# A change to a kernel

A Trainium2 kernel in raw Bass. Each change is traced through the code before it is run; then its result is given, and at the end why.

## The kernel

This version passes the check below. Parts that the changes do not touch are left out, as marked.

~~~python
from contextlib import ExitStack, contextmanager
import numpy as np
import concourse.bass as bass
from concourse import mybir
F32 = mybir.dt.float32
F16 = mybir.dt.float16
BF16 = mybir.dt.bfloat16
I32 = mybir.dt.int32
U16 = mybir.dt.uint16
ALU = mybir.AluOpType
ACT = mybir.ActivationFunctionType
AX = mybir.AxisListType
P = 128
# ... lines 14 to 114 left out
def gnn_program(nc, t_in, out):
    with ExitStack() as ctx:
        def sb(name, shape, dt):
            return ctx.enter_context(nc.sbuf_tensor(name, shape, dt))
        def sem(name):
            return ctx.enter_context(nc.semaphore(name))
# ... lines 121 to 134 left out
        identb = sb("identb", [P, P], BF16)
# ... lines 136 to 155 left out
        ps = ctx.enter_context(nc.psum_tensor("ps", [P, 8 * 512], F32))
        def bank(b, n=512, at=0):
            return ps[:, b * 512 + at:b * 512 + at + n]
        def carve(region, at, n, dt=F32):
# ... lines 160 to 198 left out
        oh_hi = [take(WROW // 2, BF16) for _ in range(OH * WCH + 1)]
        after_slots, space[0] = space[0], 16648 - 3272
        src_i, dst_i, typ_i, win_i, tile_i = (take(NCH, I32) for _ in range(5))
        dstc, winc = (take(3 * EC, I32).rearrange("p (a e) -> p a e", a=3) for _ in range(2))
        cmin, cmax, cid, cidm, cidp = (take(4)[:, 0:3] for _ in range(5))
# ... lines 204 to 225 left out
        def mask_out(n):
# ... lines 227 to 229 left out
            i = sum(q != TOTAL for q, _ in MASKS[0:n])
# ... lines 231 to 342 left out
        s_const, e_in, s_in, s_chunkin = sem("s_const"), sem("e_in"), sem("s_in"), sem("s_chunkin")
# ... lines 344 to 358 left out
        o2_copied = sem("o2_copied")
# ... lines 360 to 428 left out
        def sums_at(c, t, h):
            b, at = (2 + 3 * (h % 2) + t // 2 if t < T - SHARED else (t - (T - SHARED)) // 2), t % 2 * 256
            return ps[:, b * 512 + at:b * 512 + at + 1 + c.width]
# ... lines 432 to 442 left out
        def _(sp):
# ... lines 444 to 472 left out
            for n, (r, t) in enumerate(MASKS):
                sp.wait_ge(nm_copied, n + 1)
                row = (r + 1) % 4 * T + t
                at, _, landed = mask_out(n)
# ... lines 477 to 646 left out
                        if g:
                            sp.wait_ge(f_sum, 2 * g)
                        for q in range(2):
                            t = g + q * TH
                            sp.dma_start(xb[q], x1_d[t * P:(t + 1) * P, :]).then_inc(f_x, 16)
                    def out_rows(g):
                        for q in range(2):
                            t = g + q * TH
                            rn = P if t < T - 1 else LAST
                            sp.wait_ge(f_done, 2 * g + q + 1)
                            sp.dma_start(out[t * P:t * P + rn, :], o_tile[q][0:rn, :]).then_inc(f_out, 16)
                    for g in range(TH):
                        for m in range(STEPS_D):
                            h_load(g * STEPS_D + m)
                            if g == 0 and m == 1:
                                pq_rows_d(ci, s, 1)
                            if g == 0 and m == H_SLOTS:
                                for i in range(BLOCKS):
                                    sp.wait_ge(*d_blk_out[i].at(16 * ring_share(ROUNDS, i, BLOCKS)))
                                pq_rows_d(ci, s, 2)
                            if m == OUT_AT:
                                if g:
                                    out_rows(g - 1)
                                x1_load(g)
                    out_rows(TH - 1)
                    sp.wait_ge(f_out, 16 * T)
            layer(0, A, 0)
            end_phase(sp, 1)
            layer(1, B, 2)
            layer(2, C, 3)
            end_phase(sp, 4)
            layer(3, DD, 5)
        @block.gpsimd
        def _(pool):
            def then(ins):
                pool_n[0] += 1
                ins.then_inc(s_const, 1)
                return pool_n[0]
            pool_n = [0]
            then(nc.gpsimd.memset(identf[:, :], 0.0))
            then(nc.gpsimd.memset(identb[:, :], 0.0))
            pool.wait_ge(s_const, 2)
            then(nc.gpsimd.affine_select(out=identf[:, :], in_=identf[:, :], compare_op=ALU.not_equal, fill=1.0,
                                         base=0, pattern=[[-1, P]], channel_multiplier=1))
            then(nc.gpsimd.affine_select(out=identb[:, :], in_=identb[:, :], compare_op=ALU.not_equal, fill=1.0,
                                         base=0, pattern=[[-1, P]], channel_multiplier=1))
            then(nc.gpsimd.memset(epsc[:, :], EPS_LN))
            imp = dict(allow_small_or_imprecise_dtypes=True)
            then(nc.gpsimd.iota(iota_lo, [[1, P]], base=0, channel_multiplier=0, **imp))
            then(nc.gpsimd.iota(iota_hi, [[1, WROW]], base=0, channel_multiplier=0, **imp))
            then(nc.gpsimd.iota(winoff[:, :], [[WKEY, NW]], base=0, channel_multiplier=0, **imp))
            then(nc.gpsimd.iota(iota_w, [[1, NW]], base=0, channel_multiplier=0, **imp))
            then(nc.gpsimd.iota(cid, [[P, 3]], base=0, channel_multiplier=1, **imp))
            then(nc.gpsimd.memset(scale2[:, :], 1.0 / D))
            pool.wait_ge(s_const, 11)
            for g in range(3):
                then(nc.gpsimd.memset(scale2[32 * g:32 * g + 1, :], 1.0))
            assert pool_n[0] == 14
            pool.wait_ge(stats_done, T)
            nc.gpsimd.memset(xT[:, :, N:NP], 0.0).then_inc(xt_a_zero, 1)
            pool.wait_ge(*sems[A].proj_mm.at(2 * T))
            for i, (c, r, h) in enumerate(WT_HALVES):
                if i >= 3:
                    pool.wait_ge(v_done, i - 2)
                pool.dma_start(wt_half[i], t_in["wt_" + c.name][r].rearrange("(f p) d -> p f d", p=P)
                               [:, :, h * (D // 2):(h + 1) * (D // 2)]).then_inc(wt_in[i % 3], 16)
            end_phase(pool, 0)
            pool.wait_ge(u_in, 16 * 2)
            for j in range(DT):
                w_ = wu_half[j // 3][:, j, j % 3 * P:(j % 3 + 1) * P]
                last = nc.gpsimd.tensor_tensor(w_, w_, identf[:, :], ALU.add)
            last.then_inc(u_diag, 1)
            end_phase(pool, 1)
            nc.gpsimd.memset(b2ext[0:K2, :], 1.0)
            nc.gpsimd.memset(wub[0:K2, :, :], 0.0).then_inc(wub_cleared, 1)
            pool.wait_ge(wub_cleared, 1)
            nc.gpsimd.memset(wub[0:1, :, D:D + 1], 1.0).then_inc(wub_zero, 1)
            for k in range(2, 5):
                end_phase(pool, k)
        @block.tensor
# ... lines 727 to 732 stand in the diff
                    last = nc.tensor.transpose(ps[0:NW, (4 + s_) * 512 + a * P:(4 + s_) * 512 + (a + 1) * P],
                                               act_w[:, s_, a, :], identf[:, :])
            last.then_inc(bnd_turned, 1)
            pe.wait_ge(bnd_ready, 2)
            for i in range(2):
# ... lines 738 to 743 stand in the diff
                pe.wait_ge(wt_b_in, 16)
                for f in range(8):
                    for h in range(2):
                        last = mm(ps[0:96, 7 * 512 + (f * 2 + h) * 2:7 * 512 + (f * 2 + h) * 2 + 2],
                                  wt_b[:, h * D + f * 96:h * D + (f + 1) * 96], al2[:, h, :], start=True, stop=True)
                last.then_inc(vb_done, 1)
            def joined(g):
                j, p = g // 2, g % 2
                if g == 0:
                    pe.wait_ge(wt_a_in, 16)
                    pe.wait_ge(rhs_ready, 1)
                if g >= 2:
                    pe.wait_ge(m_copied, g - 1)
                for h in range(2):
                    for q in range(2):
                        f = (2 * p + h) * 2 + q
                        last = mm(bank(3 + p, RHS, h * RHS), wt_a[:, f * D + j * P:f * D + (j + 1) * P],
                                  rhs[:, f, :], start=(q == 0), stop=(q == 1))
                last.then_inc(m_done, 1)
            def norm_rows():
                pe.wait_ge(m_copied, 2 * DT)
                for p in range(2):
                    for j in range(DT):
                        g = 32 * (j % 3)
                        last = mm(ps[g:g + 32, (5 + p) * 512:(5 + p) * 512 + A_COLS[p]], cols[:, 2 * j:2 * j + 32], wg[p][:, j, :],
                                  start=(j < 3), stop=(j >= 3), tile_position=(0, g), skip_group_check=True)
                last.then_inc(rows2_mm, 1)
            def own_row(i):
                return groups_sel[:, i:i + 1].broadcast_to([96, P])
            def mean_spread():
                pe.wait_ge(rows2_copied, 2)
                for p in range(2):
                    last = mm(bank(3 + p, A_COLS[p]), own_row(1), rows2[:, p * A_COLS[0]:p * A_COLS[0] + A_COLS[p]],
                              start=True, stop=True)
                last.then_inc(mean_mm, 1)
            def bias_spread():
                for f in range(8):
                    mm(bank(7, HA), b1col[:, f:f + 1].broadcast_to([96, P]), rhs[:, f, 0:HA], start=(f == 0), stop=False)
                for h in range(4):
                    at = h // 2 * A_COLS[0] + h % 2 * HA
                    last = mm(bank(7, HA), own_row(0), rows2[:, at:at + HA], start=False, stop=(h == 3))
                for q in range(2):
                    at = 2 * HA + q * A.RH
                    last = mm(bank(7, A.RH, 256), own_row(0), rows2[:, at:at + A.RH], start=(q == 0), stop=(q == 1))
                last.then_inc(crow_mm, 1)
            def m_unit(i):
                if i == 0:
                    scores_of_b()
                elif i <= 2 * DT:
                    joined(i - 1)
                else:
                    (norm_rows, mean_spread, bias_spread)[i - 2 * DT - 1]()
            def turn_a_rows():
                pe.wait_ge(sa_done, 1)
                pe.wait_ge(m_centred, 2)
                for t in range(T):
                    if t == 8:
                        last.then_inc(sa_t, 1)
                        pe.wait_ge(crow_saved, 1)
                    o = 3 * 512 + t * P if t < 8 else 7 * 512 + (t - 8) * P
                    last = nc.tensor.transpose(ps[0:A.RH, o:o + P], sd[:, t, 0:A.RH], identf[:, :])
                last.then_inc(sa_t, 1)
            def g_unit(n):
                p, t = n // T, n % T
                if n == S_ROWS_AT:
                    turn_a_rows()
                if n == 0:
                    pe.wait_ge(xt_a_in, 16 * DT)
                    pe.wait_ge(xt_a_zero, 1)
                    pe.wait_ge(rows2_copied, 2)
                if t == 0:
                    pe.wait_ge(m_centred, p + 1)
                if n >= 2:
                    pe.wait_ge(*s.proj_ev.at(n - 1))
                for j in range(DT):
                    last = mm(bank(5 + n % 2, A_COLS[p]), xT[:, j, t * P:(t + 1) * P], wg[p][:, j, :],
                              start=(j == 0), stop=(j == DT - 1))
                last.then_inc(s.proj_mm.sem, 1)
            pe.sem_inc(oh_used, OH)
            pe.sem_inc(extra_used, 1)
            def window(w, u, banks, slots):
                pe.wait_ge(win_saved, w + (BANKS - banks + 1))
                pe.wait_ge(lo_ready, w + 1)
                pe.wait_ge(oh_ready, w + 1)
                for q in range(WCH):
                    last = edge_product(u % banks, u % slots * WCH + q, q == 0)
                last.then_inc(oh_used, 1)
            def edge_product(b, slot, start):
                return mm(bank(b, WROW), oh_lo[slot][0:EC, :], oh_hi[slot][0:EC, :],
                          start=start, stop=False, skip_group_check=True)
            pe.wait_ge(keys_ready, 1)
            extras = pe.value_load(tab[0:1, NW:NW + 1], min_val=0, max_val=MAXG)
            with pe.If(extras < 1):
                for w in range(NW):
                    window(w, w, BANKS_USED, OH)
                    for i in spread(w, M_WINDOWS, M_UNITS):
                        m_unit(i)
                    for n in spread(w, G_WINDOWS, 2 * T):
                        g_unit(n)
            with pe.Else():
                with pe.Fori(0, NW // SLOW) as it:
                    for u in range(SLOW):
                        w = it * SLOW + u
                        window(w, u, SLOW, SLOW)
                        e0 = pe.value_load(tab[0:1, bass.ds(w, 1)], min_val=0, max_val=MAXG)
                        e1 = pe.value_load(tab[0:1, bass.ds(w + 1, 1)], min_val=0, max_val=MAXG)
                        with pe.If(e0 < e1):
                            with pe.Fori(e0, e1) as e:
                                pe.wait_ge(extra_ready, e + 1)
                                edge_product(u, OH * WCH, False).then_inc(extra_used, 1)
                for i in range(M_UNITS):
                    m_unit(i)
                for n in range(2 * T):
                    g_unit(n)
            def score_rows(i):
                c, r, h = WT_HALVES[i]
                pe.wait_ge(wt_in[i % 3], 16 * (i // 3 + 1))
                if i:
                    pe.wait_ge(v_copied, i)
                for f in range(DT):
                    g = 32 * (f % 3)
                    last = mm(ps[g:g + 32, 7 * 512:7 * 512 + D // 2], vector_group(c, f), wt_half[i][:, f, :],
                              start=(f < 3), stop=(f >= 3), tile_position=(0, g), skip_group_check=True)
                last.then_inc(v_done, 1)
            def score_columns(i):
                n2 = 2 * WT_HALVES[i][0].heads
                pe.wait_ge(v_copied, i + 1)
                for j in range(DT // 2):
                    last = mm(bank(0, n2, v_cols(i, j)), v_rows[i % 2][0:96, j * P:(j + 1) * P], groups_sel[:, 0:n2],
                              start=True, stop=True, skip_group_check=True)
                last.then_inc(v_turned, 1)
            pe.wait_ge(*s.proj_ev.at(2 * T))
            pe.wait_ge(sa_c, 2)
            pe.wait_ge(win_saved, BANKS + NW)
            for n in range(4 * T):
                pe.wait_ge(nm_ready, n + 1)
                if n >= 2:
                    pe.wait_ge(nm_copied, n - 1)
                at = (3 + n % 2 * 2) * 512
                o = ps[:, at:at + NP // 2].bitcast(BF16)
# ... lines 884 to 889 stand in the diff
                    score_rows(n // 3)
            score_columns(11)
            pe.wait_ge(nm_copied, 4 * T)
            pe.wait_ge(pq_ready, 1)
            def turn_pair(c, p):
                n_ = 4 * c.R
                for t in range(T):
                    last = nc.tensor.transpose(ps[0:n_, 5 * 512 + t * P:5 * 512 + (t + 1) * P], pq[:, t, n_ * p:n_ * (p + 1)], identf[:, :])
                last.then_inc(pq_t, 1)
            turn_pair(A, 0)
            end_phase(pe, 0)
            def u_half(g, part):
                t, q = g // 2, g % 2
                if q == 0 and part == 0:
                    pe.wait_ge(xt_in[t % U_RING], 16 * (t // U_RING + 1))
                if g >= 2 * U_EARLY and part == 0:
                    pe.wait_ge(u_ev, g - 1)
                for j in range(part * DT // 2, (part + 1) * DT // 2):
                    last = mm(bank(u_bank(g), 384), xt_tile[t % U_RING][:, j, :], wu_half[q][:, j, :],
                              start=(j == 0), stop=(j == DT - 1), skip_group_check=True)
                if part:
                    last.then_inc(u_mm, 1)
            def u_group(g):
                u_half(g, 0)
                u_half(g, 1)
            def bias_product(h):
                if h == 0:
                    pe.wait_ge(wub_in, 16 * 4)
                    pe.wait_ge(u_ev, U_EARLY)
                else:
                    pe.wait_ge(wub_ready, 1)
                for q in range(2):
                    last = mm(ps[0:1, (3 + q) * 512:(3 + q) * 512 + 384], b2ext[0:K2, h:h + 1],
                              wub[0:K2, h, q * 384:(q + 1) * 384], start=True, stop=True)
                last.then_inc(b2_mm, 1)
            def b_attention(s):
                pe.wait_ge(wub_ready, 2)
                for i in range(B.heads * T):
                    u, k = i // T, i % T
                    pe.wait_ge(*s.p_ready.at(i + 1))
                    for a in range(0, NP, 512):
                        b = min(a + 512, NP)
                        last = mm(ps[0:K2, u * 3 * 512 + a:u * 3 * 512 + b], h2[:, k, u * K2:(u + 1) * K2],
                                  xe_b[i % XE_B][:, a:b], start=(k == 0), stop=(k == T - 1))
                    last.then_inc(s.p_used.sem, 1)
                    if i in U_AFTER_STEP:
                        u_half(*U_AFTER_STEP[i])
            def project_d(ci, s):
                def turn(e):
                    pe.wait_ge(elu_done, e + 1)
                    if e:
                        pe.wait_ge(*s.xt_done.at(e))
                    t = TILES_D[e]
                    for j in range(DT):
                        last = nc.tensor.transpose(ps[:, 6 * 512 + j * P:6 * 512 + (j + 1) * P], featv[:, t, j * P:(j + 1) * P], identf[:, :])
                    last.then_inc(s.turned.sem, 1)
                def product(q, name):
                    u, p = q // TH, q % TH
                    low, high = slice(p * P, (p + 1) * P), slice((p + TH) * P, (p + TH + 1) * P)
                    b11, t1, b21, b22 = (raw[u % 2][:, k, c, :, :] for k in range(2) for c in range(2))
                    t2, t3, t4 = wsum
                    x_bank, y_bank, z_bank = (3 * (q % 2) + i for i in range(3))
                    ext = u == 0 and name in ("P1", "P2", "P5", "P4")
                    if name == "P1":
                        at, left, right, start = x_bank, xT[:, 0:3, low], b11, True
                        if p == 0:
                            pe.wait_ge(*s.w_in[u % 2].at(64 * (u // 2 + 1)))
                        if u == 0:
                            pe.wait_ge(v_in, ci - 1)
                            pe.wait_ge(*s.xt_done.at(2 * p + 1))
                        if q >= 2:
                            pe.wait_ge(d_c21, q - 1)
                            pe.wait_ge(d_c12, q - 1)
                    elif name == "P2":
                        at, left, right, start = y_bank, xT[:, 3:6, low], b21, True
                        if q >= 2:
                            pe.wait_ge(d_c11, q - 1)
                    elif name == "P5":
                        at, left, right, start = z_bank, xs[0][:, :, low], t1, True
                        if u == 0:
                            pe.wait_ge(d_sums_x, p + 1)
                        if p == 0:
                            pe.wait_ge(d_w, 4 * u + 1)
                        if q >= 2:
                            pe.wait_ge(d_c12, q - 1)
                    elif name == "P6":
                        at, left, right, start = x_bank, xs[1][:, :, low], t2, False
                        pe.wait_ge(d_a, q + 1)
                        if p == 0:
                            pe.wait_ge(d_w, 4 * u + 2)
                    elif name == "P7":
                        at, left, right, start = x_bank, xT[:, 0:3, high], t3, False
                        pe.wait_ge(d_b, q + 1)
                        if p == 0:
                            pe.wait_ge(d_w, 4 * u + 3)
                    elif name == "P4":
                        at, left, right, start = x_bank, xT[:, 3:6, high], t4, False
                        pe.wait_ge(d_c, q + 1)
                        if p == 0:
                            pe.wait_ge(d_w, 4 * u + 4)
                    else:
                        at, left, right, start = z_bank, xs[2][:, :, low], b22, False
                        pe.wait_ge(d_c22, q + 1)
                    n_ = QE if ext else QH
                    for j in range(3):
                        last = mm(bank(at, n_), left[:, j, :], right[:, j, 0:n_], start=(start and j == 0), stop=(j == 2),
                                  skip_group_check=True)
                    last.then_inc(d_prod, 1)
                def turn_rows(ready, count, columns, number, turned_rows, part):
                    if part:
                        pe.wait_ge(d_rows, 1 if ready is sd_done else 2)
                    else:
                        pe.wait_ge(ready, count)
                    for t in range(8) if part == 0 else range(8, T):
# ... lines 1004 to 1009 stand in the diff
                    product(q, name)
                    for part, after in enumerate(("P1", "P4")):
                        round_ = q + part
                        if name == after and round_ < TH - 1 and (part == 0 or round_):
                            turn(2 * round_ + 2 + part)
                        if name == after and round_ == S_ROUND:
                            turn_rows(sd_done, ci, sd, RELS, srow_t, part)
                        if name == after and round_ == PQ_ROUND:
                            turn_rows(pq_ready, PQ_UP[ci], pq, 2 * RELS, pq_t, part)
                    if (q, name) == (0, "P2"):
                        turn(3)
            def layer(ci, c, ph):
                s = sems[c]
                def turn(t):
                    pe.wait_ge(y_done, t + 1)
                    if t:
                        pe.wait_ge(*s.xt_done.at(t))
                    for j in range(DT):
                        at = 2 * 512 + j * P
                        last = nc.tensor.transpose(ps[:, at:at + P], featv[:, t, j * P:(j + 1) * P], identf[:, :])
                    last.then_inc(s.turned.sem, 1)
                def second_layer(t):
                    if t:
                        pe.wait_ge(y_mm_used, t)
                    for h in range(2):
                        for q in range(2):
                            last = mm(bank(4 + h * 2 + q, 384 + q), o2T[h][0:K2, t * P:(t + 1) * P],
                                      wub[0:K2, h, q * 384:(q + 1) * 384 + q], start=True, stop=True)
                    last.then_inc(y_mm, 1)
                def turn_rows(ready, count, columns, number, turned_rows):
                    pe.wait_ge(ready, count)
                    at = rows_bank(c) * 512
                    for t in range(T):
                        last = nc.tensor.transpose(ps[0:number, at + t * P:at + (t + 1) * P],
                                                   columns[:, t, 0:number], identf[:, :])
                    last.then_inc(turned_rows, 1)
                if c is B:
                    turn_rows(sd_done, ci, sd, c.RH, srow_t)
                    for g in range(U_EARLY, U_BEFORE):
                        if g == U_PQ:
                            turn_rows(pq_ready, PQ_UP[ci], pq, 2 * c.RH, pq_t)
                        u_group(g)
# ... lines 1052 to 1057 stand in the diff
                    i, t = n // T, n % T
                    if t == 0:
                        pe.wait_ge(*s.w_in[i % 2].at(16 * (i // 2 + 1)))
                    if n == 0:
                        pe.wait_ge(v_in, ci - 1)
                    if i == 0:
                        pe.wait_ge(*s.xt_done.at(t + 1))
                        if n >= 2:
                            pe.wait_ge(*s.proj_ev.at(n - 1))
                    else:
                        pe.wait_ge(*s.proj_ev.at(n - 3))
                    cols = c.columns(i)
                    wv = wring[i % 2][:, 0:DT * cols].rearrange("p (j c) -> p j c", j=DT)
                    for j in range(DT):
                        last = mm(bank(n % 4 if i else n % 2, cols), xT[:, j, t * P:(t + 1) * P], wv[:, j, :],
                                  start=(j == 0), stop=(j == DT - 1))
# ... lines 1074 to 1081 stand in the diff
                        project(t)
                        if t + 1 < T:
                            turn(t + 1)
                if c is DD:
                    project_d(ci, s)
                elif c is not A:
                    for n in range(T, len(c.pieces) * T):
                        if n == c.s_rows_at:
                            turn_rows(sd_done, ci, sd, c.RH, srow_t)
                        if n == PQ_GROUP_C:
                            pe.wait_ge(pq_ready, PQ_UP[ci])
                            turn_pair(c, 0)
                        project(n)
                    end_phase(pe, ph)
                if c is A:
                    pe.sem_inc(s.p_used.sem, RING)
                if c is not DD:
                    pe.wait_ge(ones, 1 if c is A else ci)
                    body = c.unroll * c.R
                    hx = hx_a if c is A else hx_c
                    with trips(pe, c) as it:
                        for i in range(body * T):
                            m, k = i // T, i % T
                            u, r = m // c.R, m % c.R
                            n = it * (body * T) + i
                            if i == PAIR_TURN_AT:
                                pe.wait_ge(pq_ready, PQ_UP[ci] + 1)
                                turn_pair(c, 1)
                            if i == c.R * T:
                                pe.wait_ge(pq_c, PQ_UP[ci] + 1)
                            pe.wait_ge(*s.p_ready.at(n + 1))
                            pe.wait_ge(*s.hx_in[i % RING].at(it * (16 * body * T // RING) + 16 * (i // RING + 1)))
                            for t in range(T):
                                if r == 0 and k == 0 and t % TB == 0:
                                    ahead = t - (T - SHARED) + TB if t >= T - SHARED else 0
                                    pe.wait_ge(*s.saved.at((it * c.unroll + u) * T + (T + ahead)))
                                last = mm(sums_at(c, t, u), xe_of(c)[i % RING][:, t * P:(t + 1) * P],
                                          hx[:, i % RING, 0:1 + c.width],
                                          start=(r == 0 and k == 0 and t % TB == 0), stop=(r == c.R - 1 and k == T - 1),
                                          skip_group_check=True)
                            last.then_inc(s.p_used.sem, 1)
                else:
                    for g in range(TH):
                        for m in range(STEPS_D):
                            n = g * STEPS_D + m
                            pe.wait_ge(d_ready, n + 1)
                            a = a_slot[n % A_SLOTS]
                            if n == 0:
                                pe.wait_ge(d_c21, ROUNDS)
                                pe.wait_ge(d_c12, ROUNDS)
                            if n == 1:
                                pe.wait_ge(ones, ci)
                            for i, name in enumerate(PRODUCTS):
                                if g and m == 0:
                                    if i == 0 and g >= 2:
                                        pe.wait_ge(d_sums, 6 * (g - 1))
                                    if i == 1:
                                        pe.wait_ge(d_p1, g)
                                    if i >= 2:
                                        pe.wait_ge(d_sums, 6 * (g - 1) + i - 1)
                                at, block_, width = {
                                    "P1": (0, 0, FH + 1), "P2": (2, 1, FH + 1), "P5": (4, 2, FH + 1), "P3": (7, 3, FH),
                                    "P7": (6, 4, FH), "P6": (5, 5, FH), "P4": (3, 6, FH)}[name]
                                last = mm(bank(product_bank(g, i), width), a[:, at * P:(at + 1) * P], h_block(n, block_, width),
                                          start=(m == 0), stop=(m == STEPS_D - 1), skip_group_check=True)
                                if m == STEPS_D - 1 and i < 6:
                                    last.then_inc(d_mm, 1)
                            last.then_inc(d_used, 1)
            layer(0, A, 0)
            pe.wait_ge(u_diag, 1)
            pe.wait_ge(*sems[A].saved.at(5 * T))
            for g in range(U_EARLY):
                u_group(g)
# ... lines 1155 to 1160 stand in the diff
        def _(act):
            act.wait_ge(s_chunkin, 32)
            act.dma_start(wt_a.rearrange("p (f d) -> p f d", f=8), t_in["wt_a"].rearrange("(f p) d -> p f d", p=96)).then_inc(wt_a_in, 16)
            s = sems[A]
            def m_unit(i):
                if i == 0:
                    act.wait_ge(rhs_in, 16)
                    act.wait_ge(vb_done, 1)
                    vb = bank(7, 32)[0:96, :].rearrange("p (f h q) -> p f h q", f=8, h=2)
                    for q in range(2):
                        last = nc.scalar.activation(rhs[:, :, H2 + 1 + 2 * q:H2 + 3 + 2 * q], vb[:, :, :, q], ACT.Copy)
                    last.then_inc(rhs_ready, 1)
                elif i <= 2 * DT:
                    j, p = (i - 1) // 2, (i - 1) % 2
                    act.wait_ge(m_done, i)
                    o = bank(3 + p, 2 * RHS).rearrange("p (h c) -> p h c", h=2)
                    nc.scalar.activation(wg[p][:, j, 0:2 * HA].rearrange("p (h c) -> p h c", h=2), o[:, :, 0:HA], ACT.Copy)
                    nc.scalar.activation(wg[0][:, j, 2 * HA:].rearrange("p (q h) -> p h q", q=2)[:, 2 * p:2 * p + 2, :],
                                         o[:, :, HA:RHS], ACT.Copy).then_inc(m_copied, 1)
                elif i == 2 * DT + 1:
                    act.wait_ge(rows2_mm, 1)
                    for p in range(2):
                        nc.scalar.activation(rows2[:, p * A_COLS[0]:p * A_COLS[0] + A_COLS[p]],
                                             ps[0:96, (5 + p) * 512:(5 + p) * 512 + A_COLS[p]], ACT.Copy,
                                             scale=scale2[:, 0:1]).then_inc(rows2_copied, 1)
                elif i == 2 * DT + 3:
                    act.wait_ge(crow_mm, 1)
                    nc.scalar.activation(brow[:, 0:H2W], bank(7, H2W), ACT.Copy)
                    nc.scalar.activation(brow[:, H2W + 1:HA], bank(7, HA - H2W - 1, H2W + 1), ACT.Copy)
                    nc.scalar.activation(sconst[:, :], bank(7, A.RH, 256), ACT.Copy).then_inc(crow_saved, 1)
            def deviations():
                act.wait_ge(stats_done, T)
                nc.scalar.activation(sdev[:, 0, :], mv[:, :, 1], ACT.Sqrt, bias=epsc[:, 0:1]).then_inc(ln_sqrt, 1)
            def g_unit(n):
                p, t = n // T, n % T
                if n == 0:
                    act.wait_ge(ln_done, 1)
                if n == S_ROWS_AT:
                    act.wait_ge(sa_t, 1)
                    nc.scalar.activation(rows_a[0:A.RH, 0:8 * P], ps[0:A.RH, 3 * 512:5 * 512], ACT.Copy).then_inc(sa_c, 1)
                    act.wait_ge(sa_t, 2)
                    nc.scalar.activation(rows_a[0:A.RH, 8 * P:NP], ps[0:A.RH, 7 * 512:7 * 512 + 2 * P], ACT.Copy).then_inc(sa_c, 1)
                act.wait_ge(*s.proj_mm.at(n + 1))
                if n >= 3:
                    act.wait_ge(*s.hx_out[n % 3].at(16 * (n // 3)))
                rstd = sdev[:, 1, t:t + 1]
                if p == 0:
                    sums = bank(5 + n % 2, 2 * A.RH, 2 * HA)
                    last = nc.scalar.activation(sd[:, t, 0:2 * A.RH], sums, ACT.Copy, scale=rstd)
                    if t == T - 1:
                        last.then_inc(sa_done, 1)
                nc.scalar.activation(stage_a[n % 3], bank(5 + n % 2, 2 * HA), ACT.Copy, scale=rstd).then_inc(s.proj_ev.sem, 1)
            act.wait_ge(s_const, 14)
            act.wait_ge(keys_ready, 1)
            act.sem_inc(win_saved, BANKS)
            def one_hot_lo(u, w, free, made, slots):
                c0 = act.value_load(tab[0:1, bass.ds(w + TAB_C0, 1)], min_val=0, max_val=NCH - WCH)
                act.wait_ge(oh_used, free)
                for q in range(ALO):
                    last = nc.scalar.activation(lo_abs[0:EC, q * P:(q + 1) * P], iota_lo[0:EC, :], ACT.Abs,
                                                bias=nlof[0:EC, bass.ds(c0 + q, 1)])
                last.then_inc(lo_dist, 1)
                act.wait_ge(lo_dist, made)
                at = u % slots * WCH * P
                nc.scalar.activation(lo_all[0:EC, at:at + ALO * P], lo_abs[0:EC, :], ACT.Relu, bias=1.0,
                                     scale=-1.0).then_inc(lo_ready, 1)
            def save_window(w, b):
                sums = bank(b, WROW).rearrange("p (r k x) -> p r k x", r=3, k=T)
                nc.scalar.activation(counts[:, 0:3, :, bass.ds(w * W, W)], sums, ACT.Copy).then_inc(win_saved, 1)
            extras = act.value_load(tab[0:1, NW:NW + 1], min_val=0, max_val=MAXG)
            with act.If(extras < 1):
                one_hot_lo(0, 0, 1, 1, OH)
                act.wait_ge(lo_ready, 1)
                one_hot_lo(1, 1, 2, 2, OH)
                for w in range(NW + 1):
                    if w + 2 < NW:
                        act.wait_ge(lo_ready, w + 2)
                        one_hot_lo(w + 2, w + 2, w + 3, w + 3, OH)
                    if w < NW:
                        act.wait_ge(oh_used, w + (OH + 1))
# ... lines 1241 to 1265 left out
            def copy_v_rows(i):
# ... lines 1267 to 1269 left out
                nc.scalar.activation(v_rows[i % 2][0:96, :], ps[0:96, 7 * 512:7 * 512 + D // 2], ACT.Copy).then_inc(v_copied, 1)
            for n, (r, t) in enumerate(MASKS):
# ... lines 1272 to 1278 left out
                nc.scalar.activation(to, ps[:, at:at + NP // 2].bitcast(BF16), ACT.Copy).then_inc(nm_copied, 1)
# ... lines 1280 to 1289 left out
            def copy_pair(ci, c, p):
# ... lines 1291 to 1293 left out
                nc.scalar.activation(to[0:n_, :], ps[0:n_, 5 * 512:5 * 512 + NP], ACT.Copy).then_inc(pq_c, 1)
# ... lines 1295 to 1304 left out
            def project_d(ci, s):
# ... lines 1306 to 1316 left out
                def fetch_turned(e):
                    t = TILES_D[e]
                    act.wait_ge(*s.turned.at(e + 1))
                    nc.scalar.activation(xT[:, :, t * P:(t + 1) * P], ps[:, 6 * 512:6 * 512 + D].rearrange("p (j n) -> p j n", j=DT),
# ... lines 1321 to 1350 left out
                def copy_rows(turned_rows, count, number, copied, part):
                    act.wait_ge(turned_rows, count + part)
                    n_ = 2 * P if part else 8 * P
                    nc.scalar.activation(rows_d[0:number, part * 8 * P:part * 8 * P + n_], ps[0:number, 6 * 512:6 * 512 + n_],
# ... lines 1355 to 1394 left out
            def layer(ci, c, ph):
# ... lines 1396 to 1405 left out
                def fetch_turned(t):
                    act.wait_ge(*s.turned.at(t + 1))
                    nc.scalar.activation(xT[:, :, t * P:(t + 1) * P], ps[:, 2 * 512:2 * 512 + D].rearrange("p (j n) -> p j n", j=DT),
                                         ACT.Copy).then_inc(s.xt_done.sem, 1)
                def copy_rows(turned_rows, count, number, copied):
                    act.wait_ge(turned_rows, count)
                    at = rows_bank(c) * 512
                    nc.scalar.activation(rows_of(c)[0:number, :], ps[0:number, at:at + NP], ACT.Copy).then_inc(copied, 1)
                if c is B:
# ... lines 1415 to 1430 left out
                    def bias_row(h):
                        act.wait_ge(b2_mm, h + 1)
                        nc.scalar.activation(wub[0:1, h, 0:D].rearrange("p (q c) -> p q c", q=2),
                                             ps[0:1, 3 * 512:5 * 512].rearrange("p (q c) -> p q c", q=2)[:, :, 0:384],
# ... lines 1435 to 1447 left out
                    for i in range(1, B.heads * T):
# ... lines 1449 to 1451 left out
                        if i in (T + 3, 2 * T - 1):
                            u = 0 if i < 2 * T - 1 else 1
                            act.wait_ge(*s.p_used.at(RING + (u + 1) * T))
                            nc.scalar.activation(o2T[u][0:K2, :], ps[0:K2, u * 3 * 512:u * 3 * 512 + NP],
                                                 ACT.Copy).then_inc(o2_copied, 1)
# ... lines 1457 to 1544 left out
        def _(dve):
# ... lines 1546 to 1565 left out
            dve.wait_ge(s_const, 14)
# ... lines 1567 to 1583 left out
            v.tensor_reduce(bcol[0:NW, 2:3], ps[0:NW, 4 * 512:4 * 512 + 3 * P], AX.X, ALU.min)
            link(v.tensor_reduce(bcol[0:NW, 3:4], ps[0:NW, 5 * 512:5 * 512 + 3 * P], AX.X, ALU.max))
# ... lines 1586 to 1594 left out
            v.tensor_copy(lo, ps[0:1, 7 * 512:7 * 512 + NW])
            link(v.tensor_copy(num, ps[0:1, 7 * 512 + P:7 * 512 + P + NW]))
# ... lines 1597 to 1640 left out
            def total_counts(t):
# ... lines 1642 to 1647 left out
                link(v.tensor_tensor(own, own, identb[:, :], ALU.add))
# ... lines 1649 to 1718 left out
            def first_norm():
                for t in range(T):
                    x = featv[:, t, :]
                    halves = lambda ap: ap.rearrange("p (q c) -> p q c", q=2)
                    own = ps[:, 4 * 512:8 * 512].rearrange("p (h q c) -> p h q c", h=2, q=2)
# ... lines 1724 to 1770 left out
            def project_d(ci, s, rows_of_maxima):
# ... lines 1772 to 1857 left out
                for q in range(ROUNDS + 1):
# ... lines 1859 to 1880 left out
                    for _ in range(2 if q >= MAX_ROUND else 0):
# ... lines 1882 to 2007 left out
            def attention(ci, c, ph):
# ... lines 2009 to 2014 left out
                if c is not DD:
                    body = c.unroll * R
                    S_ = body * T
                    with trips(dve, c) as it:
# ... lines 2019 to 2025 left out
                        def save(u):
                            hi = it * c.unroll + u
                            dve.wait_ge(*s.p_used.at(hi * (R * T) + (RING + R * T)))
                            pair = lambda b, n: ps[:, b * 512:(b + n) * 512].rearrange("p (t c) -> p t c", c=256)[:, :, 0]
# ... lines 2030 to 2175 left out
~~~

## The check

Each version is built for the chip and then run in the instruction-level simulator with its race detector on. The run must end, and the outputs must be finite and agree with the reference within bounds. A version can fail by a data race, a semaphore race, a deadlock, NaN or inf, wrong values, a read of memory that it has not written, or a refusal by the build. The simulator fills memory that was never written with NaN and refuses most reads of bytes that still belong to an earlier tile.

## Change 1, to the kernel above

~~~diff
--- before.py
+++ after.py
@@ -727,6 +727,9 @@
         def _(pe):
             mm = nc.tensor.matmul
             pe.wait_ge(s_const, 10)
+            def keep_clock(n, at):
+                for _ in range(n):
+                    nc.tensor.transpose(ps[:, at:at + P // 2].bitcast(BF16), identb[:, :], identb[:, :])
             pe.wait_ge(bnd_ready, 1)
             for s_ in range(2):
                 for a in range(3):
@@ -738,6 +741,8 @@
                 last = nc.tensor.transpose(ps[0:1, 7 * 512 + i * P:7 * 512 + i * P + NW],
                                            bcol[0:NW, i:i + 1], identf[0:NW, 0:NW])
             last.then_inc(bnd_turned, 1)
+            pe.wait_ge(s_const, 14)
+            keep_clock(60, 3 * 512)
             s = sems[A]
             def scores_of_b():
                 pe.wait_ge(cols_in, 16)
@@ -884,6 +889,7 @@
                 for k in range(T):
                     last = nc.tensor.transpose(o[:, k * P:(k + 1) * P], nomask_h[n % MASK_RING][:, k, :], identb[:, :])
                 last.then_inc(nm_turned, 1)
+                keep_clock(5, 2 * 512)
                 if n % 3 == 2 and n // 3 < 12:
                     if n // 3:
                         score_columns(n // 3 - 1)
@@ -1004,6 +1010,7 @@
                         o = 6 * 512 + t % 8 * P
                         last = nc.tensor.transpose(ps[0:number, o:o + P], columns[:, t, 0:number], identf[:, :])
                     last.then_inc(turned_rows, 1)
+                keep_clock(36, 3 * 512)
                 turn(0)
                 turn(1)
                 for q, name in ORDER_D:
@@ -1052,6 +1059,7 @@
                         if g in B2_AFTER:
                             bias_product(B2_AFTER.index(g))
                     b_attention(s)
+                    keep_clock(24, 2 * 512 + 256)
                     end_phase(pe, ph)
                     return
                 def project(n):
@@ -1074,8 +1082,11 @@
                     last.then_inc(s.proj_mm.sem, 1)
                 if c is C:
                     second_layer(0)
+                    keep_clock(24, 3 * 512 + 256)
                     second_layer(1)
+                    keep_clock(24, 3 * 512 + 256)
                     turn(0)
+                    keep_clock(24, 3 * 512 + 256)
                     for t in range(T):
                         if t + 2 < T:
                             second_layer(t + 2)
@@ -1155,6 +1166,7 @@
             end_phase(pe, 1)
             layer(1, B, 2)
             layer(2, C, 3)
+            keep_clock(36, 3 * 512)
             end_phase(pe, 4)
             layer(3, DD, 5)
         @block.scalar
~~~

### Trace

1. The diff, hunk by hunk.
 - Hunk 1 defines `keep_clock(n, at)`: n transposes of `identb` into 64 fp32 columns of all 128 partitions at `at`. It carries no semaphore.
 - Hunk 2 waits `s_const` 14, then writes bank 3, columns 0–63, 60 times.
 - Hunk 3 writes bank 2 five times per mask step.
 - Hunk 4 writes bank 3 at the start of `project_d`.
 - Hunk 5 writes bank 2, columns 256–319, after `b_attention`.
 - Hunk 6 writes bank 3, columns 256–319, at three points in layer C.
 - Hunk 7 writes bank 3 after layer C, before `end_phase(pe, 4)`.

2. Is the operand legal? `identb` is BF16 [128,128], and the output `.bitcast(BF16)` is 64 words, so 128 BF16 columns. The Trainium skill's PSUM page says that a transpose writes its input dtype and that an aligned, even, unit-step run lands correctly. The mask loop uses the same form, `nc.tensor.transpose(o[:, k * P:...], ..., identb)`. Legal.

3. Hunk 2: is `identb` finished? The pool issues 2 memsets, 2 selects, 1 memset, 5 iotas and 1 memset (11), then 3 more, ending at `assert pool_n[0] == 14`. Waiting for 14 needs every one of them, both writers of `identb` included. Near this point the boundary code shows banks 4, 5 and 7; bank 3 is first used by `joined`, later on the same engine. Its ACT readers wait for `m_done`. Closed by the 14.

4. Hunk 3: who else is on bank 2 in the mask loop? Masks use 640 words from bank 3 or 5, hence banks 3–4 or 5–6. Score rows use bank 7 and score columns start in bank 0. The windows' readers are finished by `pe.wait_ge(win_saved, BANKS + NW)`. The next accumulation in bank 2, `sums_at`, begins with `start=` true at `t % TB == 0`, so bits left by the transposes do no harm. No conflict appears in the printed lines; the width of `v_cols` is not printed.

5. Hunk 5: `b_attention` puts u=0 in words 0–1279, so bank 2 up to column 255. ACT's `o2T[0]` copy reads those words at i = T+3. PE reaches the filler only after `p_ready` for step 2T. The bytes are disjoint but the bank is shared, so order matters. Later ACT steps presumably feed the last `p_ready`, but those lines are left out. Open, not counted.

6. Hunk 6, first two calls: `second_layer` uses banks 4–7, and the filler uses bank 3. The previous reader of bank 3 is the copy of `o2T[1]` (words 1536–2815, banks 3–5). The second-layer products consume `o2T`; the wait for it falls in lines not printed. Nothing is decided here.

7. Hunk 6, third call, directly after `turn(0)`. `turn` writes `at = 2 * 512 + j * P` for j = 0..5 (taking D = 768, as two 384-column halves show): words 1024–1791. That is all of bank 2 and columns 0–255 of bank 3. It ends with `last.then_inc(s.turned.sem, 1)`.
 ACT waits `s.turned.at(1)` and runs `nc.scalar.activation(xT[...], ps[:, 2 * 512:2 * 512 + D]...)`, reading bank 3 columns 0–255 on 128 partitions. Meanwhile PE runs 24 transposes into bank 3, columns 256–319, on the same 128 partitions.

8. Does anything order the two? The ordering for bank 3 is `pe.wait_ge(*s.xt_done.at(t))` in the next `turn`, and `xt_done.at(t + 1)` in `project`. Both are issued after the filler. `keep_clock` itself has no wait, and ACT needs only the increment on the last transpose of `turn(0)`. So reader and writer are unordered.
 Do disjoint columns save it? The Trainium skill's PSUM page says that TensorE writing while ScalarE reads one bank × quadrant collides even at disjoint columns; different banks or quadrants would be safe. All four quadrants are shared here, so this is a bank conflict. The older work stays apart by bank: `second_layer` in 4–7, `project` in 0–1, `turn` in 2–3.

9. Remaining places. Hunk 4 follows `end_phase(pe, 4)`, and the first product that needs bank 3 is q = 1 on the same engine. Hunk 7 precedes that barrier, and saves of C's sums may still be reading banks 2–4. After layer A, PE does wait `saved.at(5 * T)`. The order of saves against the last `p_ready` on DVE lies in omitted lines, so hunk 7 is a second possible conflict.

10. Ranking: the filler after `turn(0)` races with ACT's fetch of bank 3 with no wait between them, on every schedule, and it comes before hunk 7. Values would stay right, because the filler's bytes are never read. The forecast is a data race in the form of a PSUM bank conflict.

Verdict before the run: it fails with a data race (chance of passing: 12 in 100).

### Result

The version failed with a data race.

~~~text
PsumBankConflict: PSUM bank conflict (core 0): Activation READ(ps) and the earlier PE WRITE(ps) both use PSUM bank 3, partitions 0-31, and nothing orders them: the earlier instruction is PE instruction #2210 and engine Activation is only synchronized with PE instructions through #2188.
Prior Instruction I-4340 :  PE Matmult out=[dt.bfloat16@ps_set+3584:[[8192, 128], [1, 128]]] in=[dt.bfloat16@identb_set:[[128, 128], [1, 128]], dt.bfloat16@identb_set:[[128, 128], [1, 128]]] start_tensor_calc=True stop_tensor_calc=True is_transpose=True tile_size=(128, 128) tile_position=(0, 0) 
Current Instruction I-12384 : ACT Activation wait:S[layers_turned]>=1 out=[dt.float32@work_set:[[16648, 128], [1280, 6], [1, 128]]] in=[dt.float32@ps_set+1024:[[4096, 128], [1, 768]], 0, 1, 0] func=ActivationFunctionType.Copy  update:S[layers_xt_done]++1
~~~

## Trying a fix

Steps 7 and 8 found this: PE Matmult at bf16 offset 3584, bank 3 column 256, against ACT's 768-word read from 1024 after `layers_turned` 1. The filler needs a bank outside 2-3; bank 0 preserves overlap. Step 9's hunk 7 needs a `saved` wait, as after layer A.

~~~diff
--- before.py
+++ after.py
@@ -1087,5 +1087,5 @@
                     keep_clock(24, 3 * 512 + 256)
                     turn(0)
-                    keep_clock(24, 3 * 512 + 256)
+                    keep_clock(24, 0)
                     for t in range(T):
                         if t + 2 < T:
@@ -1167,4 +1167,5 @@
             layer(1, B, 2)
             layer(2, C, 3)
+            pe.wait_ge(*sems[C].saved.at((C.heads + 1) * T))
             keep_clock(36, 3 * 512)
             end_phase(pe, 4)
~~~

Bank 0 is next written by `project(0)` on PE, and its earlier reader, the `o2T[0]` copy, likely ended before layer C, so ACT's fetch meets no filler. The new wait covers saves through the next-to-last head, releasing bank 3; with alternating banks the last head should occupy 5-7 and 0-1. The risks are the unprinted starting count of `saved`, the head count and a hidden reader of bank 0. The form used after layer A makes a pass likely. Chance of passing: 82 in 100.

The patched version passed the check.

The run confirms that the reported pair is gone; the patched version was not run on a chip. Bank 0 cures the fault and leaves the filler unordered with ACT's fetch, which is harmless because the two share no bank. That the earlier readers of bank 0 have finished by then rests on left-out lines and on the passing run. "hunk 7 needs a `saved` wait" is unproven: it rests on left-out save lines. The wait may add more order than needed. The last head's place in banks 5-7 and 0-1 also rests on values that are not printed.

## Why change 1 failed

The rule is from the PSUM page of the Trainium skill: a TensorE write and a ScalarE read of one bank × quadrant must be ordered, even at disjoint columns. Before the change, the next bank-3 write was in `turn(1)`, which waits `s.xt_done.at(t)`.

On a chip (not run), the page gives `PSUM_COLLISION` and mostly wrong read data whenever the accesses overlap.

The trace in hindsight. Steps 7 and 8 decided it. The message confirms the pair, the bank, partitions 0-31 and that nothing orders the two; it names no other quadrant and no wait on `xt_done`.

Step 10 is false where it says "Values would stay right, because the filler's bytes are never read"; by the PSUM page, colliding reads return wrong data even at disjoint columns.

Steps 5, 6 and 9 left doubts on unprinted lines. The patched version keeps the filler after `b_attention` and the first two calls of hunk 6 as they were and passed, so the doubts of steps 5 and 6 did not show in the simulator. Step 9's second possible conflict stays undecided: the failing run reported nothing on it, and the patched version put a wait before that filler.

To carry over. When TensorE writes such as filler transposes are added, compare their PSUM banks and quadrants with every ScalarE or VectorE access that may still be running or may start meanwhile. Where both touch one bank and quadrant, find the wait that orders the two, in either direction; free columns in the same bank do not separate them, while a different bank or quadrant does.
